# A change to a kernel

A Trainium2 kernel in raw Bass. Each change is traced through the code before it is run; then its result is given, and at the end why.

## The inputs

From the reference program:

~~~python
kernel_name = 'mk_seq_preln_d1_jaxref_r4_531247'
_drawn_inputs = setup_inputs
def setup_inputs(seed: int=0):
    np.random.seed(seed)
    _w = jnp.asarray
    def _L0_attn_setup():
        import jax, jax.numpy as jnp
        import numpy as np
        D_MODEL = 256
        NHEAD = 16
        HEAD_DIM = D_MODEL // NHEAD
        key = jax.random.key(seed)
        ks = jax.random.split(key, 5)
        s = 1.0 / np.sqrt(D_MODEL)
        x = jax.random.normal(ks[0], (4, 512, D_MODEL), dtype=jnp.float32)
        W_qkv = jax.random.uniform(ks[1], (D_MODEL, 3 * D_MODEL), jnp.float32, -s, s)
        b_qkv = jax.random.uniform(ks[2], (3 * D_MODEL,), jnp.float32, -s, s)
        W_out = jax.random.uniform(ks[3], (D_MODEL, D_MODEL), jnp.float32, -s, s)
        b_out = jax.random.uniform(ks[4], (D_MODEL,), jnp.float32, -s, s)
        return {'x': x, 'W_qkv': W_qkv, 'b_qkv': b_qkv, 'W_out': W_out, 'b_out': b_out}
    _L0_attn_in = _L0_attn_setup()
    def _L0_ffn_setup():
        import jax, jax.numpy as jnp
        import numpy as np
        B, L, D, H, E, TOP_K = (4, 512, 256, 1024, 8, 2)
        LN_EPS = 1e-05
        key = jax.random.key(seed)
        ks = jax.random.split(key, 8)
        x = jax.random.normal(ks[0], (B, L, D), dtype=jnp.float32)
        gate_w = jax.random.normal(ks[1], (D, E), dtype=jnp.float32) / np.sqrt(D)
        w1 = jax.random.normal(ks[2], (E, D, H), dtype=jnp.float32) / np.sqrt(D)
        b1 = jnp.zeros((E, H), dtype=jnp.float32)
        w2 = jax.random.normal(ks[3], (E, H, D), dtype=jnp.float32) / np.sqrt(H)
        b2 = jnp.zeros((E, D), dtype=jnp.float32)
        gamma = jnp.ones((D,), dtype=jnp.float32)
        beta = jnp.zeros((D,), dtype=jnp.float32)
        return {'x': x, 'gate_w': gate_w, 'w1': w1, 'b1': b1, 'w2': w2, 'b2': b2, 'gamma': gamma, 'beta': beta}
    _L0_ffn_in = _L0_ffn_setup()
    _d = {'L0_attn_x': _L0_attn_in['x'], 'L0_attn_W_qkv': _L0_attn_in['W_qkv'], 'L0_attn_b_qkv': _L0_attn_in['b_qkv'], 'L0_attn_W_out': _L0_attn_in['W_out'], 'L0_attn_b_out': _L0_attn_in['b_out'], 'L0_ffn_gate_w': _L0_ffn_in['gate_w'], 'L0_ffn_w1': _L0_ffn_in['w1'], 'L0_ffn_b1': _L0_ffn_in['b1'], 'L0_ffn_w2': _L0_ffn_in['w2'], 'L0_ffn_b2': _L0_ffn_in['b2'], 'L0_ffn_gamma': _L0_ffn_in['gamma'], 'L0_ffn_beta': _L0_ffn_in['beta']}
    _x0 = _d['L0_attn_x']
    _d['L0_attn_x'] = jax.random.normal(jax.random.fold_in(jax.random.key(seed), 1), (8, 512, 256), dtype=_x0.dtype)
    del _x0
    return _d
def setup_inputs(seed=0):
    import zlib
    import numpy as np
    out = dict(_drawn_inputs(seed))
    spreads = {'L0_ffn_b1': (0.0, 0.314),
     'L0_ffn_b2': (0.0, 0.1),
     'L0_ffn_gamma': (1.0, 0.2),
     'L0_ffn_beta': (0.0, 0.1)}
    factors = {}
    for name, (base, spread) in spreads.items():
        noise = np.random.default_rng([zlib.crc32(name.encode()), seed]).standard_normal(out[name].shape)
        drawn = base * np.exp(spread * noise) if base else spread * noise
        out[name] = jnp.asarray(drawn.astype(out[name].dtype))
    for name, factor in factors.items():
        out[name] = (out[name] * factor).astype(out[name].dtype)
    return out
~~~

## The kernel

This version passes the check below. Parts that the changes do not touch are left out, as marked.

~~~python
import math
from contextlib import ExitStack
import concourse.bass as bass
import concourse.mybir as mybir
ALU = mybir.AluOpType
ACT = mybir.ActivationFunctionType
AX = mybir.AxisListType
F32 = mybir.dt.float32
F16 = mybir.dt.float16
BF16 = mybir.dt.bfloat16
I32 = mybir.dt.int32
P = 128
# ... lines 13 to 16 left out
        self.base, self.at, self.end = base, start, end
    def take(self, words, dt=F32, **dims):
        a, self.at = self.at, self.at + words
# ... lines 20 to 29 left out
        self.engine, self.past = engine, {}
    def wait_ge(self, sem, value):
        if value > self.past.get(sem, 0):
            self.past[sem] = value
            self.engine.wait_ge(sem, value)
class Steps:
    def __init__(self, sem):
        self.sem, self.count = sem, 0
# ... lines 38 to 41 left out
def build(nc, t):
    B, T, D = t["L0_attn_x"].shape
    E, _, F = t["L0_ffn_w1"].shape
# ... lines 45 to 56 left out
    TILE = 256
    TC = TILE // P
    TILES = N * TOPK // TILE + E - 1
    SC = TILES * TC
# ... lines 61 to 72 left out
    PARTS = []
# ... lines 74 to 77 left out
    PART_OF = [i for i, (_, n, _) in enumerate(PARTS) for _ in range(n)]
    LAST_PART = len(PARTS) - 1
    ctx = ExitStack()
    with ctx:
        sems = {}
        def sem(name):
            if name not in sems:
                sems[name] = ctx.enter_context(nc.semaphore(name))
            return sems[name]
# ... lines 87 to 124 left out
        slot_token = [keep.take(n * TC + LOCAL, I32) for _, n, _ in PARTS]
        b1_now = [keep.take(FC) for _ in range(2)]
        share = keep.take(TC * E, c=TC, e=E)
        weight = [keep.take(TC) for _ in range(2)]
        weight_u = [keep.take(TC) for _ in range(2)]
# ... lines 130 to 162 left out
        moments = a2.take(TT * 6, t=TT, s=6)
        mean_var = a2.take(TT * 2, t=TT, s=2)
        newton = [a2.take(2 * TT, n=2, t=TT) for _ in range(3)]
        shift = a2.take(2 * TT, n=2, t=TT)
        one_more = a2.take(TT)
        logit = a2.take(TT * E, t=TT, e=E)
        g1, g2 = a2.take(TT * E, t=TT, e=E), a2.take(TT * E, t=TT, e=E)
        first, second, gap, one, share_1 = (a2.take(TT) for _ in range(5))
        choice = a2.take(TT * TOPK * E, t=TT, k=TOPK, e=E)
        orders = a2.take(TT * TOPK, t=TT, k=TOPK)
        chosen = a2.take(TT * E // 2, BF16, t=TT, e=E)
        before = a2.take(TT * E, t=TT, e=E)
        by_choice = a2.take(TT * TOPK * E, t=TT, k=TOPK, e=E)
        rank, chunk, row_base, slot_at = (a2.take(TT * TOPK, dt, t=TT, k=TOPK) for dt in (F32, I32, F32, F32))
        slot_index = [a2.take(TT * TOPK, I32, t=TT, k=TOPK) for _ in range(2)]
        counts = a2.take((TT + 1) * E)
        shares = a2.take(TT * E, t=TT, e=E)
        a1 = Area(weights, MIDDLE.start * EW, MIDDLE.stop * EW)
        x_in = [a1.take(TT * D, t=TT, d=D) for _ in range(4)]
        x_norm = [a1.take(TT * D, t=TT, d=D) for _ in range(2)]
        x_T = [a1.take(KC * T, k=KC, t=T) for _ in range(2)]
        w_qkv = a1.take(KC * 3 * D, k=KC, n=3 * D)
        b_qk = a1.take(2 * KC)
        b_v = a1.take(D)
        qk_full = [a1.take(T) for _ in range(2)]
        qk_part = [a1.take(2 * T // 2, F16, s=2, t=T) for _ in range(2 * KC)]
        v_out = a1.take(2 * TT * D, t=TT, h=H, d=2 * HD)
        moments_1 = [a1.take(2 * TT * 6, t=2 * TT, s=6) for _ in range(2)]
        mean_var_1 = [a1.take(2 * TT * 2, t=2 * TT, s=2) for _ in range(2)]
        newton_1 = [[a1.take(2 * TT) for _ in range(4)] for _ in range(2)]
        a3 = Area(arena, W_AT, W_END)
        y = [a3.take(TC * D, c=TC, d=D) for _ in range(2)]
        left, tiles_int, first_chunk, source_chunk = (a3.take(E, dt) for dt in (F32, I32, I32, I32))
        tiles_e, ends, starts, ones_e, newly = (a3.take(E) for _ in range(5))
        ended = a3.take(max(n for _, n, _ in PARTS) * E, j=max(n for _, n, _ in PARTS), e=E)
        table = a3.take(2 * E * LOCAL, I32, e=E, c=2 * LOCAL)
        a4 = Area(arena, HEAD, STACKS_END)
        gathered = [a4.take(TC * ROW, c=TC, d=ROW) for _ in range(3)]
        assert a4.at <= HEAD + 2 * 2 * (HQ * T // 2)
        xt_high = [a4.take(KC * TILE // 2, F16, k=KC, s=TILE) for _ in range(2)]
        xt_low = [a4.take(KC * TILE // 2, F16, k=KC, s=TILE) for _ in range(2)]
        h_32 = [a4.take(2 * TILE, c=2, s=TILE) for _ in range(2)]
        a5 = Area(arena, STACKS_END, STACKS_END + HG * PT_LEN)
        h_high = a5.take(FC * TILE // 2, F16, c=FC, s=TILE)
        h_low = a5.take(FC * TILE // 2, F16, c=FC, s=TILE)
        b2_all = a5.take(E * D)
        weighed_b2 = [a5.take(TC * D, c=TC, d=D) for _ in range(2)]
        w_sb = weights[:, :].rearrange("p (e w) -> p e w", e=E)
        w_16 = weights[:, :].bitcast(F16).rearrange("p (e m k s w) -> p e m k s w", e=E, m=2, k=2, s=2)
        matrices = [(e_, m_) for e_ in [*range(E - LATE, E), *range(E - LATE)] for m_ in range(2)]
        pieces = [(e_, m_, k_) for e_ in range(E) for m_ in range(2) for k_ in range(2)]
        late_pieces = pieces[4 * (E - LATE):4 * (E - LATE) + LENT]
        splits = late_pieces + [piece for piece in pieces if piece not in late_pieces]
        W_SPLITS = len(splits)
        raw_buffer, raw_count, raw_before, loaded = [], [], [], ([], [])
        for i in range(W_SPLITS):
            s_ = 0 if i < LENT else i % 2
            raw_buffer.append(s_)
            raw_before.append(loaded[s_][-1] if loaded[s_] else None)
            loaded[s_].append(i)
            raw_count.append(len(loaded[s_]))
        def parts_of(i):
            e_, m_, k_ = splits[i]
            return (w_high, w_low) if i < LENT else (w_16[:, e_, m_, k_, 0, :], w_16[:, e_, m_, k_, 1, :])
        UNIT = 48
        M_SLOTS = 5
        COMBOS = 5
        E_USES = [(j, ((h, 0, 0),)) if part == 0 else (j, ((h, 3, 0), (h, 1, P)))
                  for h in range(HQ) for part in range(2) for j in range(PAIR)]
        E_USES += [(j, ((0, 2, 0), (1, 2, 2 * P))) for j in range(PAIR)]
        W_ORDER = (0, 3, 1, 2)
        AHEAD = 2 * M_SLOTS + 2
        table_of = {}
        def at(tick, stage, n):
            table_of.setdefault(tick, []).append((stage, n))
        for u in range(UNITS):
            base = u * UNIT
            for i in range(COMBOS):
                at(base + (2, 11, 20, 30, 39)[i], "combo", (u, i))
            at(base + 18, "mask", (u, 0))
# ... lines 243 to 249 stand in the diff
            if u + 3 < UNITS:
                at(base - 4, "load_unit", u + 3)
            if u + 1 < UNITS:
                at(base + 54, "load_v", u + 1)
            after = base + UNIT
            for i, kt in enumerate(W_ORDER):
                at(after + (6, 16, 24, 34)[i], "weigh", (u, kt))
            at(after + 41, "copy_o", u)
            late = u >= UNITS - 2
            at(after + 51, "keep_o", u)
            at(after + (84 if late else 70), "move_o", u)
            at(after + (130 if late else 98), "invert", u)
            at(after + (136 if late else 104), "keep_inverse", u)
            at(after + (176 if late else 128 if u % NG else 158), "move_inverse", u)
            if u % 2 == 1:
                at(after + (216 if late else 156), "divide", divmod(u // 2, KC))
        for i in range(len(matrices) - EARLY):
# ... lines 267 to 273 stand in the diff
        for i, base in enumerate(split_ticks):
            at(base - 20, "load_raw", i)
            at(base, "high_weights", i)
            at(base + 9, "low_weights", i)
            if i < LENT:
                at(base + 15, "store_weights", i)
        for i in range(LENT):
            at(UNITS * UNIT - 4, "load_late", i)
        ranked_at = {}
# ... lines 283 to 289 stand in the diff
                at(base + 181 + 12 * half, "copy_out", (b, half))
                at(base + 193 + 12 * half, "add_out", (b, half))
            for tt in range(TT):
                at(base + 196 + 3 * tt + 9 * (tt // 2), "moments", (b, tt))
            at(base + 218, "variance", b)
            for step in range(13):
                at(base + 220 + 2 * step, "rsqrt", (b, step))
            at(base + 246, "shifts", b)
            for tt in range(TT):
                at(base + 263 + 4 * tt, "scale_rows", (b, tt))
                at(base + 279 + 4 * tt, "scale_sum", (b, tt))
            at(base + 288, "gamma", b)
            at(base + 300, "beta", b)
            at(base + 308, "acc_out", b)
            at(base + 326, "rows_out", b)
            for k in range(KC):
                at(base + 331 + 14 * k, "turn_x", (b, k))
                at(base + 336 + 14 * k, "copy_x", (b, k))
            at(base + 372, "gate", b)
            at(base + 377, "copy_gate", b)
            base += 48 if b < B - 2 else 0
            for step in range(11):
                at(base + 390 + 3 * step, "choose", (b, step))
            at(base + 423, "gate_gap", b)
            at(base + 425, "chosen", b)
            at(base + 443, "gap_exp", b)
            at(base + 457, "count", b)
            at(base + 463, "copy_count", b)
            for step in range(6):
                at(base + 461 + 3 * step, "gate_weights", (b, step))
                at(base + 478 + 3 * step, "rank", (b, step))
            at(base + 505, "shares_out", b)
            for tt in range(TT):
                at(base + 506 + 12 * tt, "place", (b, tt))
            ranked_at[b] = base + 496
        for i, (batches, n, first_tile) in enumerate(PARTS):
            base = max(ranked_at[batches - 1] + 16, 7 * NG * UNIT + 88)
            for step in range(12):
                at(base + 3 * step, "lay_out", (i, step))
            at(base + (8 if i == 0 else 56), "table", i)
            for e_ in range(E):
                at(base + (44 if i == 0 else 72) + 4 * e_, "lay_slots", (i, e_))
        over = UNITS * UNIT
        TILE_TICKS = 42
        at(over - 58, "gather", 0)
        at(over - 52, "gather", 1)
        at(over + 36, "b2", 0)
        for j in range(-1, TILES):
            base = over + 58 + TILE_TICKS * j
            if j + 1 < TILES:
                at(base, "turn", j + 1)
                at(base + 2, "bias", j + 1)
                at(base + 3, "turn_high", j + 1)
                at(base + 5, "turn_low", j + 1)
                for c2 in range(FC // 2):
                    at(base + 21 + 5 * c2, "hidden", (j + 1, c2))
                    at(base + 26 + 5 * c2, "gelu", (j + 1, c2))
                    at(base + 29 + 5 * c2, "split_hidden", (j + 1, c2))
                at(base + 46, "weigh_b2", j + 1)
            if j >= 0:
                for p in range(FC // 2):
                    at(base + 1 + 5 * p, "expert_out", (j, p))
                at(base + 25, "make_y", j)
                if j + 2 < TILES:
                    at(base + 8, "gather", j + 2)
                at(base + 31, "scatter", j)
        timetable = [(stage, n) for tick in sorted(table_of) for stage, n in table_of[tick]]
        place_of = {step: i for i, step in enumerate(timetable)}
        TURNS, O_BANK = (4, 5, 6), 7
        BANKS_A_UNIT = len(E_USES)
        TAKEN_BY = {"top_turn": "top_copy", "out_proj": "copy_out", "turn_x": "copy_x", "gate": "copy_gate",
                    "count": "copy_count"}
        uses, side, freed = [], {}, {"act_freed": 0, "exped": 0}
        for stage, n in timetable:
            if stage == "combo":
                for i in range(2):
                    freed["exped"] += 1
                    uses.append((("combo", n), ("combo", n), "exped", freed["exped"]))
            elif stage in TAKEN_BY:
                freed["act_freed"] += 1
# ... lines 370 to 421 left out
        def tensor(pe):
# ... lines 423 to 522 left out
            def first_top_turn():
                w.wait_ge(sem("top_split"), 1)
                w.wait_ge(sem("v_added"), 2 * B)
                turn_tops(banks[:, O_BANK, :]).then_inc(sem("first_top"), 1)
            def top_turn(u):
                w.wait_ge(sem("top_split"), u + 1)
# ... lines 529 to 577 left out
            def turn_tokens(j):
# ... lines 579 to 583 left out
                for k in range(KC):
                    for c in range(TC):
# ... lines 586 to 591 left out
            def hidden(j, c2):
                if c2 == 0:
                    w.wait_ge(sem("laid_out"), PART_OF[j] + 1)
# ... lines 595 to 612 left out
            def expert_out(j, pair):
# ... lines 614 to 620 left out
                for c in range(TC):
# ... lines 622 to 660 left out
        def scalar(act):
# ... lines 662 to 807 left out
            def weigh_b2(j):
                w.wait_ge(sem("laid_out"), PART_OF[j] + 1)
# ... lines 810 to 814 left out
                for c in range(TC):
# ... lines 816 to 866 left out
        def vector(v):
# ... lines 868 to 964 left out
            def find_scales():
# ... lines 966 to 971 left out
            def find_scales_2():
                w.wait_ge(sem("all_tops"), 1)
# ... lines 974 to 998 left out
            def maxima(u, slot):
                pair, out = max_banks(u, slot), top[u % 2]
                w.wait_ge(sem("scored"), max_use(u, slot) + 1)
                if u >= 2 and slot == 0:
                    w.wait_ge(sem("top_split"), u - 1)
# ... lines 1004 to 1017 left out
            def add_out(b, half):
                w.wait_ge(sem("with_bias"), b + 1)
# ... lines 1020 to 1148 left out
            def lay_out(i, step):
# ... lines 1150 to 1153 left out
                if step == 0:
# ... lines 1155 to 1161 left out
                    if i == LAST_PART:
                        own.mark(v.tensor_copy(slot_token[i], spare_row[:, 0:1].broadcast_to([P, n * TC + LOCAL])))
# ... lines 1164 to 1166 left out
                elif step == 2:
                    m = own.mark(v.tensor_scalar(tiles_int, left, float(TILE - 1 if i == LAST_PART else 0), None, ALU.add))
# ... lines 1169 to 1180 left out
                elif step == 8:
                    own.mark(v.tensor_scalar(first_chunk, starts, float(TC), None, ALU.mult))
                    own.mark(v.tensor_scalar(source_chunk, taken, float(TC), None, ALU.mult))
# ... lines 1184 to 1197 left out
            def lay_slots(i, e_):
                w.wait_ge(own.sem, laid_at[0])
                w.wait_ge(sem("table_in"), 16 * (i + 1))
                to = v.value_load(first_chunk[0:1, e_:e_ + 1], min_val=0, max_val=PARTS[i][1] * TC)
# ... lines 1202 to 1210 left out
            def stage_bias(j):
                if j >= 2:
                    w.wait_ge(sem("gelu"), FC // 2 * (j - 1))
                w.wait_ge(sem("laid_out"), PART_OF[j] + 1)
# ... lines 1215 to 1217 left out
            def turn_low(j):
# ... lines 1219 to 1225 left out
                m = own.mark(v.scalar_tensor_tensor(
                    share, iota_16[:, 0:E].unsqueeze(1).broadcast_to([P, TC, E]), tile_f[:, j:j + 1], g[:, :, D:ROW],
# ... lines 1228 to 1245 left out
            def make_y(j):
# ... lines 1247 to 1250 left out
                if j >= 2:
                    w.wait_ge(sem("added"), 32 * (j - 1))
                for c in range(TC):
# ... lines 1254 to 1274 left out
            for stage, n in timetable:
# ... lines 1276 to 1283 left out
                elif stage == "find_scales":
                    find_scales()
                elif stage == "find_scales_2":
                    find_scales_2()
# ... lines 1288 to 1324 left out
        def gpsimd(g):
            w = Once(g)
            own = Steps(sem("pool_steps"))
            own.mark(g.memset(ident, 0.0))
            own.mark(g.memset(ident_h, 0.0))
            own.mark(g.memset(mask_b, 0.0))
            own.mark(g.memset(ones_b, 1.0))
            m = own.mark(g.memset(upper_b, 1.0))
            w.wait_ge(own.sem, m)
            g.affine_select(out=ident, in_=ident, compare_op=ALU.not_equal, fill=1.0, base=0, pattern=[[-1, P]],
                            channel_multiplier=1)
            g.affine_select(out=ident_h, in_=ident_h, compare_op=ALU.not_equal, fill=1.0, base=0, pattern=[[-1, P]],
                            channel_multiplier=1)
            g.affine_select(out=mask_b, in_=mask_b, compare_op=ALU.is_ge, fill=NEG, base=0, pattern=[[-1, P]],
                            channel_multiplier=1)
            g.affine_select(out=upper_b, in_=upper_b, compare_op=ALU.is_gt, fill=0.0, base=0, pattern=[[1, P]],
                            channel_multiplier=-1)
            g.iota(b_out[:, 0:P].bitcast(I32), [[1, P]], base=0, channel_multiplier=0)
            g.iota(b_out[:, P:P + E].bitcast(I32), [[-1, E]], base=E, channel_multiplier=0)
            g.iota(spare_row, [[0, LOCAL]], base=N, channel_multiplier=1)
            g.iota(token_of, [[P, NT]], base=0, channel_multiplier=1).then_inc(sem("consts"), 1)
            w.wait_ge(sem("qk_own"), 1)
            g.partition_all_reduce(Q_ALL, Q_OWN, P, bass.bass_isa.ReduceOp.max).then_inc(sem("qk_all"), 1)
            for s in range(4):
                g.memset(k_st[s], float(2 ** SHIFT))
            g.memset(v_out[:, :, :, HD:2 * HD], 1.0).then_inc(sem("memory_set"), 1)
            def top_split(u):
                w.wait_ge(sem("maxed"), M_SLOTS * (u + 1))
                if u > 1:
                    w.wait_ge(sem("side_made"), side_made("top_turn", u - 1))
                elif u == 1:
                    w.wait_ge(sem("first_top"), 1)
                m = own.mark(g.tensor_scalar(top_small, top[u % 2], 2.0 ** -SHIFT, None, ALU.mult))
                w.wait_ge(own.sem, m)
                m = own.mark(g.tensor_copy(top_part[:, 0], top_small))
                w.wait_ge(own.sem, m)
                g.tensor_tensor(top_part[:, 1], top_small, top_part[:, 0], ALU.subtract).then_inc(sem("top_split"), 1)
            def divide(b, k):
                for half in range(2):
                    w.wait_ge(sem(f"inverse_moved{half}"), 16 * (KC * b + k + 1))
                    w.wait_ge(sem(f"o_moved{half}"), 32 * (KC * b + k + 1))
                g.tensor_tensor(o_inverse[k], o_dense[k], o_inverse[k], ALU.mult).then_inc(sem("o_divided"), 1)
            def place(b, tt):
                w.wait_ge(sem("slots_known"), b + 1)
                w.wait_ge(sem("spare_slots"), 16)
                for i, (batches, _, _) in enumerate(PARTS):
                    if b >= batches:
                        w.wait_ge(sem("table_in"), 16 * (i + 1))
                for k in range(TOPK):
                    g.indirect_dma_start(
                        slots_dram[:, :], bass.IndirectOffsetOnAxis(slot_index[b % 2][:, tt, k:k + 1], 0),
                        token_of[:, TT * b + tt:TT * b + tt + 1], None).then_inc(sem(f"placed{b % 2}"), 16)
            def mask(u, part):
                p = p_T[u % 2]
                if part < 2:
                    w.wait_ge(sem("exped"), exp_use(u, 4 * part + 4))
                    two = p[:, 2 * part:2 * part + 2, :]
                    areas = ((two[:, :, 0:P], [[0, 2], [1, P]]), (two[:, :, T:T + 2 * P], [[0, 2], [0, 2], [1, P]]))
                else:
                    w.wait_ge(sem("exped"), exp_use(u, BANKS_A_UNIT))
                    areas = ((p[:, :, 2 * T:2 * T + P], [[0, HG], [1, P]]),)
                for area, pattern in areas:
                    m = g.affine_select(out=area, in_=area, compare_op=ALU.is_ge, fill=0.0, base=0, pattern=pattern,
                                        channel_multiplier=-1)
                m.then_inc(sem("masked"), 1)
            def gather(j):
                batches = PARTS[PART_OF[j]][0]
                w.wait_ge(sem("laid_out"), PART_OF[j] + 1)
                w.wait_ge(sem("rows_out"), 16 * batches)
                w.wait_ge(sem("shares_out"), 16 * batches)
                if j >= 3:
                    w.wait_ge(sem("x_turned_2"), j - 2)
                    w.wait_ge(sem("weight"), j - 2)
                else:
                    w.wait_ge(sem("scored_T"), BANKS_A_UNIT * (UNITS - 2))
                for c in range(TC):
                    g.indirect_dma_start(
                        gathered[j % 3][:, c, :], None, rows_dram[:, :],
                        bass.IndirectOffsetOnAxis(slot_of(j, c), 0)).then_inc(sem(f"gathered{j % 3}"), 16)
            def slot_of(j, c):
                i = PART_OF[j]
                column = TC * (j - PARTS[i][2]) + c
                return slot_token[i][:, column:column + 1]
            def scatter(j):
# ... lines 1409 to 1415 stand in the diff
                        y[j % 2][:, c, :], None, compute_op=ALU.add).then_inc(sem("added"), 16)
            top_split(0)
            for stage, n in timetable:
                if stage == "mask":
                    mask(*n)
                elif stage == "top_split":
                    top_split(n)
                elif stage == "divide":
# ... lines 1424 to 1430 stand in the diff
                elif stage == "with_bias":
                    w.wait_ge(sem("x_again"), 16 * (n + 1))
                    w.wait_ge(sem("vectors_in"), 96)
                    g.tensor_tensor(x2, x2, over_tiles(b_out), ALU.add).then_inc(sem("with_bias"), 1)
                elif stage == "gamma" and n < B - 2:
                    w.wait_ge(sem("rows_scaled"), n + 1)
                    m = own.mark(g.tensor_tensor(rows, rows, over_tiles(gamma), ALU.mult))
                elif stage == "beta" and n < B - 2:
                    w.wait_ge(own.sem, m)
                    g.tensor_tensor(rows, rows, over_tiles(beta), ALU.add).then_inc(
                        sem("beta_added"), 1)
                elif stage == "gather":
                    gather(n)
                elif stage == "scatter":
                    scatter(n)
        def sync(sp):
            w = Once(sp)
            sp.dma_start(w_qkv, t["L0_attn_W_qkv"].rearrange("(k p) n -> p k n", p=P)).then_inc(sem("w_qkv_in"), 16)
            bias = t["L0_attn_b_qkv"]
            sp.dma_start(b_qk, bias[0:2 * D].rearrange("(c p) -> p c", p=P), allow_slow_non_contiguous=True).then_inc(
                sem("w_qkv_in"), 16)
            sp.dma_start(b_v, rows_of(bias[2 * D:3 * D])).then_inc(sem("w_qkv_in"), 16)
            w.wait_ge(sem("numbers"), 1)
            sp.dma_start(gamma, rows_of(t["L0_ffn_gamma"])).then_inc(sem("vectors_in"), 16)
            sp.dma_start(beta, rows_of(t["L0_ffn_beta"])).then_inc(sem("vectors_in"), 16)
            sp.dma_start(b_out, rows_of(t["L0_attn_b_out"])).then_inc(sem("vectors_in"), 16)
            sp.dma_start(w_out, t["L0_attn_W_out"].rearrange("(k p) n -> p k n", p=P)).then_inc(sem("vectors_in"), 16)
            sp.dma_start(gate_w, t["L0_ffn_gate_w"].rearrange("(k p) e -> p k e", p=P)).then_inc(sem("vectors_in"), 16)
            sp.dma_start(b1_sb, t["L0_ffn_b1"].rearrange("e (c p) -> p e c", p=P),
                         allow_slow_non_contiguous=True).then_inc(sem("vectors_in"), 16)
            sp.dma_start(slots_dram.rearrange("(e p c) o -> p e (c o)", e=E, p=P),
                         spare_row.unsqueeze(1).broadcast_to([P, E, LOCAL])).then_inc(sem("spare_slots"), 16)
            w.wait_ge(sem("rows_zero"), 1)
            sp.dma_start(rows_dram[N:N + P, 0:D], rows[:, 0, :]).then_inc(sem("spare_rows"), 16)
            sp.dma_start(rows_dram[N:N + P, D:ROW], rows[:, 1, 0:E]).then_inc(sem("spare_rows"), 16)
            for b in range(PARTS[0][0], B):
                sp.dma_start(rows_dram[b * T:(b + 1) * T, 0:D].rearrange("(t p) d -> p t d", p=P), rows).then_inc(
                    sem("spare_rows"), 16)
                sp.dma_start(rows_dram[b * T:(b + 1) * T, D:ROW].rearrange("(t p) e -> p t e", p=P),
                             rows[:, :, 0:E]).then_inc(sem("spare_rows"), 16)
            w.wait_ge(sem("spare_rows"), 32 * (B - PARTS[0][0] + 1))
            sp.dma_start(acc_dram[N:N + P, :], rows[:, 0, :]).then_inc(sem("spare_acc"), 16)
            def load_unit(u):
                b, g = divmod(u, NG)
                s = u % 4
                if u >= 4:
                    w.wait_ge(sem("scored_T"), BANKS_A_UNIT * (u - 3))
                w.wait_ge(sem("memory_set"), 1)
                w.wait_ge(sem(f"qk_store{g // 2}"), 48 * (b + 1))
                w.wait_ge(sem(f"qk_store{KC + g // 2}"), 48 * (b + 1))
                for j in range(PAIR):
                    here = slice(HALF_ROWS * j, HALF_ROWS * j + STACK)
                    for stack, which in ((q_st[s], 0), (k_st[s], 1)):
                        sp.dma_start(stack[here, :, :],
                                     qk_dram[which, b, g * HG + j:(g + 1) * HG:PAIR].rearrange("h s d t -> (s d) h t")
                                     ).then_inc(sem(f"qk_in{s}"), 16)
            def load_v(u):
                b, g = divmod(u, NG)
                if u >= 2:
                    w.wait_ge(sem("weighed"), TT * (u - 1))
                w.wait_ge(sem("v_store"), 16 * (b + 1))
                w.wait_ge(sem("tops"), 2 * LATE)
                sp.dma_start(v_one[u % 2].rearrange("p t h d -> p t (h d)"),
                             v_dram[b].rearrange("(t p) h d -> p t (h d)", p=P)[
                                 :, :, g * HG * 2 * HD:(g + 1) * HG * 2 * HD]).then_inc(sem(f"v_in{u % 2}"), 16)
            def keep_o(u):
                w.wait_ge(sem("o_copied"), u + 1)
                if u >= 2:
                    w.wait_ge(sem(f"o_moved{u % 2}"), 32 * (u // 2))
                sp.dma_start(o_dram[u % 2], o_raw).then_inc(sem("o_kept"), 16)
            def move_o(u):
                b, g = divmod(u, NG)
                k, half = divmod(g, 2)
                if b > 0:
                    w.wait_ge(sem("o_divided"), KC * (b - 1) + k + 1)
                w.wait_ge(sem("o_kept"), 16 * (u + 1))
                if u >= 2:
                    w.wait_ge(sem(f"inverse_kept{u % 2}"), 16 * (u // 2))
                heads = o_dram[u % 2].rearrange("(h s) t -> h s t", h=HG)
                sp.dma_start(o_dense[k][HG * HD * half:HG * HD * (half + 1), :], heads[:, 0:HD, :]).then_inc(
# ... lines 1511 to 1622 left out
            w.wait_ge(sem("added"), 16 * SC)
# ... lines 1624 to 1647 left out
~~~

## The check

Each version is built for the chip and then run in the instruction-level simulator with its race detector on. The run must end, and the outputs must be finite and agree with the reference within bounds. A version can fail by a data race, a semaphore race, a deadlock, NaN or inf, wrong values, a read of memory that it has not written, or a refusal by the build. The simulator fills memory that was never written with NaN and refuses most reads of bytes that still belong to an earlier tile.

## Change 1, to the kernel above

~~~diff
--- before.py
+++ after.py
@@ -243,7 +243,7 @@
             at(base + 36, "mask", (u, 1))
             at(base + 45, "mask", (u, 2))
             if u + 1 < UNITS:
-                at(base - 8, "top_split", u + 1)
+                at(base - 14, "top_split", u + 1)
                 at(base + 5, "top_turn", u + 1)
                 at(base + 10, "top_copy", u + 1)
                 at(base + 16, "top_in", u + 1)
@@ -267,7 +267,8 @@
             at(i * 36 + 30, "load_weights", i + EARLY)
             at(i * 36 + 90, "magnitude", i + EARLY)
         at(8 * 36 + 60, "find_scales", 0)
-        at(8 * 36 + 80, "find_scales_2", 0)
+        at(8 * 36 + 74, "all_tops", 0)
+        at(8 * 36 + 92, "find_scales_2", 0)
         split_ticks = [392 + 32 * i for i in range(LENT)]
         split_ticks += [base + tick for base in range(3 * NG * UNIT, 7 * NG * UNIT, NG * UNIT)
                         for tick in (66, 84, 114, 130, 146, 162, 178)][:W_SPLITS - LENT]
@@ -283,7 +284,7 @@
         for b in range(B):
             base = (b + 1) * NG * UNIT
             at(base + 142, "load_again", b)
-            at(base + 168, "with_bias", b)
+            at(base + 186, "with_bias", b)
             base += 78 if b == B - 1 else 8
             for half in range(2):
                 at(base + 175 + 12 * half, "out_proj", (b, half))
@@ -1409,7 +1410,7 @@
                 w.wait_ge(sem("y_made"), j + 1)
                 w.wait_ge(sem("acc_out"), 16 * PARTS[PART_OF[j]][0])
                 for c in range(TC):
-                    if TC * j + c > 0:
+                    if j > 0 and (c == 0 or PART_OF[j] == LAST_PART):
                         w.wait_ge(sem("added"), 16 * (TC * j + c))
                     g.indirect_dma_start(
                         acc_dram[:, :], bass.IndirectOffsetOnAxis(slot_of(j, c), 0),
@@ -1424,7 +1425,7 @@
                     divide(*n)
                 elif stage == "place":
                     place(*n)
-                elif stage == "find_scales":
+                elif stage == "all_tops":
                     w.wait_ge(sem("own_tops"), 1)
                     g.partition_all_reduce(S_TOP[:, 0:5], S_TMP[:, 0:5], P, bass.bass_isa.ReduceOp.max).then_inc(
                         sem("all_tops"), 1)
~~~

### Trace

1. Hunks, in order.
   - `top_split` for u+1 moves from base-8 to base-14 (Pool; `top_small`, `top_part`, semaphores `maxed`, `side_made`, `top_split`).
   - A new stage `all_tops` at tick 362, and `find_scales_2` from 368 to 380.
   - `with_bias` from base+168 to base+186 (`x2`, `x_again`, `with_bias`).
   - `scatter` drops some waits on `added` (`acc_dram`).
   - Pool's partition reduce of `S_TMP` into `S_TOP` runs at `all_tops` instead of `find_scales` (tick 348).

2. `top_split`, data. It still waits `maxed` ≥ 5(u+1), and `side_made` for the previous `top_turn` or `first_top`. So `top` is complete and `top_part` is free whatever the tick. For u+1=2 the tick is 34, and `top_turn` 1 is at tick 5.

3. `top_split`, order. Could the earlier place block Pool in a cycle? Combos run at base+2, 11, 20, 30, 39. If the maxima of unit u+2 ride on the combos of u, the fifth comes at 48u+39, while `top_split(u+2)` is now at 48u+34. Pool would then stall before `mask(u,1)` at 48u+36. The lines that place the maxima are left out. The consumer of that mask is the weighing of u, from 48(u+1)+6. The weighings at 48u+6 to 48u+34 belong to u-1, whose last mask is at 48u-3. Nothing printed at or before 48u+39 needs a Pool stage of the window 34 to 39. `place` can land on tick 34, and its printed consumer, the table, is later. The stall costs time only.

4. `all_tops`. Vector's `find_scales` is at 348, Pool's reduce at 362 behind `w.wait_ge(sem("own_tops"), 1)`, and Vector's `find_scales_2` at 380 behind `w.wait_ge(sem("all_tops"), 1)`. In Pool's order the reduce precedes `top_split(9)` at 384-14 = 370. So if Vector stands at 380, the reduce is not stuck behind a `top_split` that needs later maxima. Pool stages before 362 include `top_split(8)` at 322 and `mask(7,0)` at 354, both fed by earlier ticks. No cycle appears.

5. Could `S_TMP` be overwritten between 348 and 380? Vector's wait on `all_tops` stands inside `find_scales_2`, so the reduce was already unordered with any Vector work in between. The widened span adds Vector stages from 368 to 380, whose printed names do not touch these scratch columns. The first `high_weights` is at 392, still after 380. `load_raw(0)` at 372 now precedes `find_scales_2` in the timetable; its waits are left out. Pool has a branch for the new stage name, and Pool's old `find_scales` branch is the one renamed, so the reduce is issued once.

6. `with_bias`. `add_out(b, 0)` is at base+8+193 = base+201 and waits `with_bias` ≥ b+1; Pool now issues it at base+186. Stages that newly precede it are `top_split` at base+178 and `mask` at +180. For b=7, base is 1536: the stage goes from 1704 to 1722, now behind `scatter(2)` at 1709, whose `make_y(2)` is at 1703. `add_out(7)` is at 1536+78+193 = 1807. Order is kept, and the `x_again` wait stays.

7. `scatter`, waits. j=0: neither chunk waits. j=1 outside the last part: c=0 waits 32, c=1 nothing. Last part: c=0 waits 32j, c=1 waits 32j+16. Can a wait on `added` be met by mixed increments? Each wait equals the sum of everything issued before it. `make_y` waits 32(j-1), and scatter j-1 cannot start before that same value. The final wait is 16·SC. All are unambiguous.

8. `scatter`, memory. Now c=0 and c=1 of one tile are in flight together with `compute_op=ALU.add`. The Trainium skill's DMA page warns that an accumulate's read and write are not held together, so a shared row would lose an addition. Can the chunks share a row? Padding tokens are N+p in every column, so two padded chunks would collide. But `slot_token` is filled with `spare_row` only under `if i == LAST_PART`, and `tiles_int` adds `TILE-1` only there; earlier parts take whole tiles with 0 added. A full tile holds one expert's 256 slots, and a token picks an expert once, so the rows differ. The last part, with padding, keeps every wait for j>0. Part 0 starts at tile 0 and covers fewer batches than B (`range(PARTS[0][0], B)`), so tile 0 is not padded.

9. Could disjoint rows still be reported as overlapping? `place` already issues two indirect writes into `slots_dram` with no wait between them, which argues for real addresses, though those do not accumulate.

10. Weighing: no fault is found. The riskiest access is the second accumulate of a tile beside the first. It is closed by distinct tokens in full tiles and by the `PART_OF[j] == LAST_PART` wait. The forecast is a pass.

Verdict before the run: it passes the check (chance of passing: 83 in 100).

### Result

The version passed the check. It also gave the right result on a Trainium2 chip.

## Why change 1 passed

A near version failed with a data race:

~~~text
RaceCondition: Single-core race (core 0)
READ(out) without proper synchronization with prior op WRITE(out) that updates added to 720, but this READ only waited on added >= 704. Both are SDMA packets (numbered per (queue, engine) ring, over the whole run, in the order their producers registered them): prior is packet #158 on SWDGE queue 0 (qPoolDynamic) engine 0; current is packet #159 on SWDGE queue 0 (qPoolDynamic) engine 0: same ring (engine 0), but no packet from #158 up to (not including) #159 carries DMB, and a bit on the later packet itself orders nothing before it. Remedy: DMB on the earlier packet (or one between them) if the [cut]
[cut]
~~~

From that version to this one:

~~~diff
--- before.py
+++ after.py
@@ -1410,7 +1410,7 @@
                 w.wait_ge(sem("y_made"), j + 1)
                 w.wait_ge(sem("acc_out"), 16 * PARTS[PART_OF[j]][0])
-                if j > 0:
-                    w.wait_ge(sem("added"), 16 * TC * j)
                 for c in range(TC):
+                    if j > 0 and (c == 0 or PART_OF[j] == LAST_PART):
+                        w.wait_ge(sem("added"), 16 * (TC * j + c))
                     g.indirect_dma_start(
                         acc_dram[:, :], bass.IndirectOffsetOnAxis(slot_of(j, c), 0),
~~~

The easiest place to break is `scatter`, where the two accumulates of one tile can now be in flight together. The Trainium skill's DMA page states the rule: an accumulating DMA reads its destination and writes it later with nothing holding the bytes, so a write landing in between is lost, and the earlier semaphore must be awaited.

The near version waited `16 * TC * j` once per tile. Its message fits tile 22, with TC = 2: both chunks stood behind 704 = 16·44, chunk 0 raises `added` to 720, and chunk 1's read waited only for 704. The message adds that sharing ring engine 0 orders nothing here.

The new condition gives chunk 1 the wait `16 * (TC * j + c)` = 720 when `PART_OF[j] == LAST_PART`. Tile 22 must be in the last part, since the condition adds a wait before its chunk 1 only there and the race is gone. That the common row is a spare row N+p is likely: the message names no row. The code supports it, since the `spare_row` fill of `slot_token` and the `TILE - 1` round-up are both printed under `i == LAST_PART`.

Earlier parts add 0 instead, so they seem to round down to whole tiles of one expert, whose two chunks hold different tokens; the division itself is left out. Their missing chunk-1 wait therefore met no shared row in this run.

The trace in hindsight. The forecast was right. Step 6's list of stages that newly precede `with_bias` is incomplete: for b = 2 to 7, `place(b-2, 0)` also lands at base+178, between the old tick and the new one. It did no harm. 

Step 8 decided it: padding repeats a spare row across chunks, and only the last part pads. Its claim that tile 0 is unpadded leans on `range(PARTS[0][0], B)`, while the list of parts is left out. Step 3 assumed where the maxima sit, and step 5 judged Vector work by stage names; those lines are left out too.

The passing run settles steps 3 to 6 for this program: no deadlock and no race from the moved stages. It also bears on step 9: unwaited pairs outside the last part raised nothing, while the near version's tile 22 did, so the checker likely compares the real rows.

To carry over. When a wait between two accumulating indirect DMAs is dropped for some tiles, check which tiles can repeat a destination row, padding rows included, and that exactly those keep a wait on the immediately preceding DMA's count.
